# A change to a kernel

A Trainium2 kernel in Tile for eight cores. Each change is traced through the code before it is run; then its result is given, and at the end why.

## The inputs

From the reference program:

~~~python
kernel_name = 'mk_seq_postln_d1_jaxref_r8_92af12'
~~~

The reference program's inputs, by name, type and shape, before any split over the cores:

~~~text
L0_attn_x: bfloat16 [8, 1024, 128]
L0_attn_gamma: bfloat16 [128]
L0_attn_beta: bfloat16 [128]
L0_attn_f_in_w: bfloat16 [512, 128]
L0_attn_f_conv_w: bfloat16 [256, 1, 4]
L0_attn_f_conv_b: bfloat16 [256]
L0_attn_f_xproj_w: bfloat16 [40, 256]
L0_attn_f_dt_w: bfloat16 [256, 8]
L0_attn_f_dt_b: bfloat16 [256]
L0_attn_f_A_log: bfloat16 [256, 16]
L0_attn_f_D: bfloat16 [256]
L0_attn_f_out_w: bfloat16 [128, 256]
L0_attn_b_in_w: bfloat16 [512, 128]
L0_attn_b_conv_w: bfloat16 [256, 1, 4]
L0_attn_b_conv_b: bfloat16 [256]
L0_attn_b_xproj_w: bfloat16 [40, 256]
L0_attn_b_dt_w: bfloat16 [256, 8]
L0_attn_b_dt_b: bfloat16 [256]
L0_attn_b_A_log: bfloat16 [256, 16]
L0_attn_b_D: bfloat16 [256]
L0_attn_b_out_w: bfloat16 [128, 256]
L0_ffn_Wg: bfloat16 [128, 8]
L0_ffn_bg: bfloat16 [8]
L0_ffn_W0: bfloat16 [8, 128, 512]
L0_ffn_b0: bfloat16 [8, 512]
L0_ffn_W1: bfloat16 [8, 128, 512]
L0_ffn_b1: bfloat16 [8, 512]
L0_ffn_W2: bfloat16 [8, 512, 128]
L0_ffn_b2: bfloat16 [8, 128]
~~~

## The kernel

This version passes the check below. Parts that the changes do not touch are left out, as marked.

~~~python
import concourse.bass as bass
import concourse.tile as tile
from concourse import mybir
F32 = mybir.dt.float32
FR = mybir.dt.float32r
BF = mybir.dt.bfloat16
HF = mybir.dt.float16
ACT = mybir.ActivationFunctionType
ALU = mybir.AluOpType
AX = mybir.AxisListType
EPS = 1e-5
T = 1024
K = 512
def input_shard_spec():
    return {"L0_attn_x": (("core_a", "core_b", "hbm"), None, None)}
def kernel(tc, ins, outs):
    nc = tc.nc
    out = outs[0]
    x = ins["L0_attn_x"]
    dirs = ("f", "b")
    def P_(d, name):
        return ins["L0_attn_%s_%s" % (d, name)]
    with (
        tc.sbuf_pool(name="const", bufs=1) as cp,
        tc.tile_pool(name="dram", bufs=1, space=bass.MemoryType.DRAM) as dp,
    ):
        ps_ctx = tc.psum_pool(name="ps", bufs=1)
        pp = ps_ctx.__enter__()
        mm_ctx = tc.psum_pool(name="psm", bufs=1)
        cur = [mm_ctx.__enter__(), dict(tag="mm", bufs=2)]
        def mmt(shape, dtype, name):
            return cur[0].tile(shape, dtype, name=name, **cur[1])
        psq_ctx = tc.psum_pool(name="psq", bufs=1)
# ... lines 34 to 40 stand in the diff
                 "b": [("b0", ins["L0_ffn_b0"][:].rearrange("e (c p) -> (e c) p", p=128), 32),
                       ("b1", ins["L0_ffn_b1"][:].rearrange("e (c p) -> (e c) p", p=128), 32)]}
        for d in dirs:
            for nm in ("conv_b", "dt_b", "D"):
                vlist[d].append((d + nm, P_(d, nm)[:].rearrange("(h p) -> h p", h=2), 2))
            NV = sum(n for _, _, n in vlist[d])
            vec[d] = cp.tile([NV, 128], BF, name="vec" + d)
            r0 = 0
# ... lines 49 to 79 stand in the diff
        W2 = cp.tile([128, 8, 4, 128], BF, name="W2")
        ones = cp.tile([128, 128], BF, name="ones")
        nc.vector.memset(ones[:], 1.0)
        mhalf = cp.tile([128, 8], F32, name="mhalf")
        nc.vector.memset(mhalf[:], -0.5)
# ... lines 85 to 90 stand in the diff
        nc.vector.tensor_copy(out=ident32[:], in_=ident[:])
        xhi = cp.tile([128, T + 6], HF, name="xhi")
        xlo = cp.tile([128, T + 6], HF, name="xlo")
        for t in (xhi, xlo):
            nc.gpsimd.memset(t[:, 0:3], 0.0)
            nc.gpsimd.memset(t[:, T + 3:T + 6], 0.0)
        r = cp.tile([128, 8, 128], F32, name="r")
        vecT, aneg, dgD, outwT, chi, clo, zwT, xpT, dtT, hst = {}, {}, {}, {}, {}, {}, {}, {}, {}, {}
        c_dram = {(d, q): dp.tile([16, K], F32, name="cd%s%d" % (d, q)) for d in dirs for q in range(2)}
        u32, sz, dt, duT, BT = {}, {}, {}, {}, {}
        def col(nm, i=0):
            d, r0 = rows[nm]
# ... lines 103 to 190 stand in the diff
            pz = []
            for h in range(2):
                ps2 = mmt([128, 512], F32, "psz") if late else pq.tile([128, 512], F32, name="psz", tag="Q%d" % h)
                pz.append(ps2)
                for k, xt in enumerate((xhi, xlo)):
                    nc.tensor.matmul(ps2[:], lhsT=zwT[d][:, h, :], rhs=xt[:, 3 + q * K:3 + q * K + K], start=(k == 0), stop=(k == 1))
            yield
            for h in range(2):
                if late:
                    nc.scalar.copy(out=sz[(d, q)][:, h, :], in_=pz[h][:])
                else:
                    nc.scalar.activation(out=sz[(d, q)][:, h, :], in_=pz[h][:], func=ACT.Silu)
# ... lines 203 to 247 stand in the diff
                ps2 = mmt([128, K], F32, "psd")
                pd.append(ps2)
# ... lines 250 to 279 stand in the diff
                pass
        def norm(wp, src, dst, n, tag):
            st = wp.tile([128, n, 6], F32, name="st" + tag, bufs=1)
            mv = wp.tile([128, n, 2], F32, name="mv" + tag, bufs=1)
            for c in range(n):
                nc.vector.bn_stats(out=st[:, c, :], in_=src[:, c, :])
            for c in range(n):
                nc.vector.bn_aggr(out=mv[:, c, :], in_=st[:, c, :])
            rs = wp.tile([128, n], F32, name="rs" + tag, bufs=1)
            nc.vector.tensor_scalar_add(rs[:], mv[:, :, 1], EPS)
            nc.gpsimd.tensor_tensor(out=rs[:], in0=rs[:], in1=mhalf[:, 0:n], op=ALU.pow)
            yield
            for c in range(n):
                nc.vector.tensor_scalar(out=dst[:, c, :], in0=src[:, c, :], scalar1=mv[:, c, 0:1], scalar2=rs[:, c:c + 1],
                                        op0=ALU.subtract, op1=ALU.mult)
        Wg32 = cp.tile([128, 8], F32, name="Wg32")
        nc.vector.tensor_copy(out=Wg32[:], in_=Wg[:])
        xTs, wgts, accs = {}, {}, {}
        def gating(th, gp):
            def tg(t):
                return dict(bufs=1) if gp is cp else dict(tag=t, bufs=1 if t == "dg" else 2)
            c0 = th * 4
            x1 = gp.tile([128, 4, 128], F32, name="x1%d" % th, **tg("chi"))
            yield from norm(gp, r[:, c0:c0 + 4, :], x1, 4, "a%d" % th)
            yield
            tp = mmt([128, 4, 128], F32, "tp1")
            for c in range(4):
                nc.tensor.transpose(tp[:, c, :], x1[:, c, :], ident32[:])
            yield
            xT32 = gp.tile([128, 4, 128], F32, name="xT32%d" % th, **tg("clo"))
            nc.scalar.copy(out=xT32[:], in_=tp[:])
            xT = xTs[th] = gp.tile([128, 4, 128], HF, name="xT%d" % th, **tg("clo"))
            nc.scalar.copy(out=xT[:], in_=tp[:])
            yield
            lg = mmt([128, 4, 8], F32, "lg")
            for c in range(4):
                nc.tensor.matmul(lg[:, c, :], lhsT=xT32[:, c, :], rhs=Wg32[:], start=True, stop=True)
            yield
            ls = gp.tile([128, 4, 8], F32, name="ls%d" % th, bufs=1)
            nc.vector.tensor_tensor(out=ls[:], in0=lg[:], in1=bgB[:].unsqueeze(1).to_broadcast([128, 4, 8]), op=ALU.add)
            mx = gp.tile([128, 4, 8], F32, name="mx%d" % th, bufs=1)
            rep = gp.tile([128, 4, 8], F32, name="rep%d" % th, bufs=1)
            for c in range(4):
                nc.vector.max(out=mx[:, c, :], in_=ls[:, c, :])
            sm = gp.tile([128, 4, 1], F32, name="sm%d" % th, bufs=1)
            nc.vector.tensor_tensor(out=sm[:], in0=mx[:, :, 0:1], in1=mx[:, :, 1:2], op=ALU.add)
            nc.vector.memset(mx[:, :, 2:8], 3.0e38)
            e1 = gp.tile([128, 4, 8], F32, name="e1%d" % th, bufs=1)
            nc.vector.scalar_tensor_tensor(out=e1[:], in0=ls[:], scalar=2.0, in1=sm[:].to_broadcast([128, 4, 8]),
                                           op0=ALU.mult, op1=ALU.subtract)
            nc.scalar.activation(out=e1[:], in_=e1[:], func=ACT.Tanh, scale=0.5)
            for c in range(4):
                nc.vector.match_replace(out=rep[:, c, :], in_to_replace=mx[:, c, :], in_values=ls[:, c, :], imm_value=-3.0e38)
            nc.vector.tensor_tensor(out=rep[:], in0=rep[:], in1=ls[:], op=ALU.not_equal)
            yield
            nc.vector.scalar_tensor_tensor(out=e1[:], in0=e1[:], scalar=1.0, in1=rep[:], op0=ALU.add, op1=ALU.mult)
            wgt = wgts[th] = gp.tile([128, 4, 8], F32, name="wgt%d" % th, bufs=1)
            nc.vector.tensor_scalar_mul(wgt[:], e1[:], 0.5)
            wb = gp.tile([128, 4, 8], BF, name="wb%d" % th, bufs=1)
            nc.vector.tensor_copy(out=wb[:], in_=wgt[:])
            yield
            tw = mmt([8, 4, 128], BF, "tw")
# ... lines 342 to 348 stand in the diff
            for c in range(4):
                nc.tensor.matmul(pb[:, c, :], lhsT=wT[:, c, :], rhs=b2[:], start=True, stop=True)
            yield
# ... lines 352 to 382 stand in the diff
            yield 2
            yield from zproj("b", 0)
            yield from stage("b", 0)
            yield 3
            nc.sync.dma_start(out=W1[:], in_=ins["L0_ffn_W1"][:, :, :].rearrange("e p h -> p e h"))
            yield
            nc.sync.dma_start(out=W0[:], in_=ins["L0_ffn_W0"][:, :, :].rearrange("e p h -> p e h"))
            yield
            nc.sync.dma_start(out=W2[:], in_=ins["L0_ffn_W2"][:, :, :].rearrange("e (c p) k -> p e c k", p=128))
            yield
            while 2 not in done:
                yield
            yield from gating(1, cp)
            yield 4
        phases = [("f", 0, True), ("f", 1, False), ("b", 1, True), ("b", 0, False)]
        pairs = [(ph, np_) for ph in range(4) for np_ in range(8)]
        state = {}
        yps = {}
        mt = {}
        cnt = [0]
        def diag(i):
            ph, np_ = pairs[i]
# ... lines 405 to 411 stand in the diff
            else:
                for c in range(4):
                    for j in range(2):
                        nc.scalar.activation(out=Dg[:, c, :, j], in_=ident[:], func=ACT.Copy, scale=BT[key][:, c, n + j:n + j + 1])
            return Dg
        def qmm(i, h, Dg):
            key = phases[pairs[i][0]][0:2]
            Q = pq.tile([128, K, 2], F32, name="Q%d" % h, tag="Q%d" % h)
            for c in range(4):
                nc.tensor.matmul(Q[:, c * 128:(c + 1) * 128, :].rearrange("p t j -> p (t j)"), lhsT=duT[key][:, c, h * 128:(h + 1) * 128],
                                 rhs=Dg[:, c, :, :].rearrange("p t j -> p (t j)"), start=True, stop=True)
            return Q
        def ymm(i, j):
            ph, np_ = pairs[i]
            key = phases[ph][0:2]
            if np_ == 0 and j == 0:
                yps[ph] = [pp.tile([128, K], F32, name="y%d" % h, tag="y%d" % h) for h in range(2)]
                for h in range(2):
                    nc.tensor.matmul(yps[ph][h][:], lhsT=dgD[key[0]][:, h, :], rhs=u32[key][:, h, :], start=True, stop=False)
            for h in range(2):
                nc.tensor.matmul(yps[ph][h][:], lhsT=identr[:], rhs=mt[(i, j)][:, h, :], start=False, stop=(np_ == 7 and j == 1))
        ygs = {}
        done = set()
        pos = {}
        def finish_y(ph):
            key = phases[ph][0:2]
            yg = ygs[ph] = wp.tile([128, 2, K], F32, name="yg", bufs=1)
            for h in range(2):
                nc.vector.tensor_tensor(out=yg[:, h, :], in0=yps[ph][h][:], in1=sz[key][:, h, :], op=ALU.mult)
        def finish_o(ph):
            d, q = phases[ph][0:2]
            po = pos[ph] = mmt([128, 4, 128], F32, "po")
            ygv = ygs[ph][:].rearrange("k h (p c) -> k h c p", c=4)
            for c in range(4):
                for h in range(2):
                    nc.tensor.matmul(po[:, c, :], lhsT=ygv[:, h, c, :], rhs=outwT[d][:, h, :], start=(h == 0), stop=(h == 1))
        def finish_r(ph):
            d, q = phases[ph][0:2]
            done.add(ph)
            nc.vector.tensor_tensor(out=r[:, q * 4:q * 4 + 4, :], in0=pos[ph][:], in1=r[:, q * 4:q * 4 + 4, :], op=ALU.add)
        As = {}
        def exps(i, h):
            ph, np_ = pairs[i]
            d, q = key = phases[ph][0:2]
            for j in range(2):
                n = np_ * 2 + j
                a = As[(i, h, j)] = wp.tile([128, K], F32, name="a", bufs=8)
                nc.scalar.activation(out=a[:], in_=dt[key][:, h, :], func=ACT.Exp, scale=aneg[d][:, h, n:n + 1])
        Cbs = {}
        def cload(g):
            ph, np_ = pairs[g * 2]
            key = phases[ph][0:2]
            Cbs[g] = wp.tile([128, 4, K], F32, name="Cb", bufs=2)
            nc.sync.dma_start(out=Cbs[g][:], in_=c_dram[key][np_ * 2:np_ * 2 + 4, :].unsqueeze(0).to_broadcast([128, 4, K]))
        LAG = 2
        NP = len(pairs)
        gen = background()
        marks = [0]
        quota = 0.0
        def pump(n):
            for _ in range(n):
                v = next(gen, None)
                if v is not None:
                    marks[0] = v
        ms = tc.manual_schedule()
        ms.__enter__()
        cload(0)
        Dgs = {0: diag(0)}
        hq = []
        exps(0, 0)
        exps(0, 1)
        Dgs[1] = diag(1)
        def step(i):
            if i < NP and i % 2 == 0 and i // 2 + 1 < NP // 2:
                need = pairs[i + 2][0]
                while marks[0] < need:
                    pump(1)
                cload(i // 2 + 1)
            if i < NP:
                ph, np_ = pairs[i]
                d, q, first = phases[ph]
                Hs = [wp.tile([128, 2, K], F32, name="H", bufs=6) for j in range(2)]
            for h in range(2):
                if i < NP:
                    Q = qmm(i, h, Dgs[i])
                    for j in range(2):
                        n = np_ * 2 + j
                        a = As[(i, h, j)]
                        init = 0.0 if first else hst[d][:, n, h:h + 1]
                        H = Hs[j]
                        if d == "f":
                            nc.vector.tensor_tensor_scan(out=H[:, h, :], data0=a[:], data1=Q[:, :, j], initial=init, op0=ALU.mult, op1=ALU.add)
                        else:
                            nc.vector.tensor_tensor_scan(out=H[:, h, ::-1], data0=a[:, ::-1], data1=Q[:, ::-1, j], initial=init, op0=ALU.mult, op1=ALU.add)
# ... lines 506 to 509 left out
                if h == 0:
                    for hd, n, H in hq:
                        e = K - 1 if hd == "f" else 0
                        nc.scalar.copy(out=hst[hd][:, n, :], in_=H[:, :, e])
                    hq.clear()
                if h == 1:
                    if i + 2 < NP:
                        Dgs[i + 2] = diag(i + 2)
                    if i < NP:
                        for j in range(2):
                            n = np_ * 2 + j
                            H = Hs[j]
                            if first:
                                hq.append((d, n, H))
                            m = wp.tile([128, 2, K], FR, name="m", bufs=5)
                            eng = nc.vector if cnt[0] % 16 == 15 else nc.gpsimd
                            cnt[0] += 1
                            eng.tensor_tensor(out=m[:], in0=H[:], in1=Cbs[i // 2][:, n % 4, :].unsqueeze(1).to_broadcast([128, 2, K]), op=ALU.mult)
# ... lines 528 to 539 left out
        ms.__exit__(None, None, None)
        every, mine = {}, {}
        for th in range(2):
            every[th] = wp.tile([128, 8, 4, 128], BF, name="every%d" % th, tag="Cb")
            mine[th] = wp.tile([128, 4, 128], BF, name="mine%d" % th, tag="dtT", bufs=2)
        ov = out[:, :, :].rearrange("r (q p c) d -> q p r c d", p=128, c=4)
        psq_ctx.__exit__(None, None, None)
        mm_ctx.__exit__(None, None, None)
        psg_ctx = tc.psum_pool(name="psg", bufs=1)
        pg_ = psg_ctx.__enter__()
        cur[:] = [pg_, dict(tag="gt", bufs=1)]
        G = {}
        chunks = [(th, e, c) for th in (1, 0) for e in range(8) for c in range(4)]
        hgs, pys = {}, {}
        def updown(k):
            th, e, c = chunks[k]
            xr = xTs[th][:].rearrange("p c k -> p (c k)")
            G[k] = [pg_.tile([128, 512], F32, name=nm, bufs=nb) for nm, nb in (("pg", 2), ("ph", 3))]
            nc.tensor.matmul(G[k][0][:], lhsT=W1[:, e, c * 128:(c + 1) * 128], rhs=xr, start=True, stop=True)
            nc.tensor.matmul(G[k][1][:], lhsT=W0[:, e, c * 128:(c + 1) * 128], rhs=xr, start=True, stop=True)
        def glu(k):
            th, e, c = chunks[k]
            if c == 0:
                hgs[(th, e)] = wp.tile([128, 4, 512], HF, name="hg", tag="H", bufs=6)
            hg = hgs[(th, e)]
            sg = wp.tile([128, 512], HF, name="sg", tag="a", bufs=8)
            nc.scalar.activation(out=sg[:], in_=G[k][0][:], func=ACT.Silu, bias=col("b1", e * 4 + c))
            if c == 1 or (c == 0 and e % 3 == 0):
                hb = wp.tile([128, 512], HF, name="hb", tag="a", bufs=8)
                nc.scalar.activation(out=hb[:], in_=G[k][1][:], func=ACT.Identity, bias=col("b0", e * 4 + c))
                nc.gpsimd.tensor_tensor(out=hg[:, c, :], in0=hb[:], in1=sg[:], op=ALU.mult)
            else:
                nc.vector.scalar_tensor_tensor(out=hg[:, c, :], in0=G[k][1][:], scalar=col("b0", e * 4 + c), in1=sg[:],
                                               op0=ALU.add, op1=ALU.mult)
        def proj(k):
            if not 0 <= k - 4 < len(chunks):
                return
            th, e, t = chunks[k - 4]
            if t == 0:
                pys[(th, e)] = pp.tile([128, 4, 128], F32, name="py", tag="y%d" % (e % 2))
            for c in range(4):
                nc.tensor.matmul(pys[(th, e)][:, t, :], lhsT=hgs[(th, e)][:, c, t * 128:(t + 1) * 128], rhs=W2[:, e, c, :],
                                 start=(c == 0), stop=(c == 3))
        def combine(k):
            if k < 8 or k % 4 != 0 or k - 8 >= len(chunks):
                return
            th, e, _ = chunks[k - 8]
            ty = wp.tile([128, 4, 128], F32, name="ty", tag="a", bufs=8)
            nc.vector.tensor_tensor(out=ty[:], in0=pys[(th, e)][:], in1=wgts[th][:, :, e:e + 1].to_broadcast([128, 4, 128]), op=ALU.mult)
            (nc.vector if e == 7 else nc.gpsimd).tensor_tensor(out=accs[th][:], in0=accs[th][:], in1=ty[:], op=ALU.add)
        def finish(th):
            yield from norm(wp, accs[th][:], mine[th], 4, "b%d" % th)
            yield
            with tc.collective(replica_groups=[list(range(8))], shared_outs=[every[th][:]], sems=1) as cc:
                (recv,) = cc.sems
                cc.remote_dma_broadcast_einops(every[th][:], mine[th][:], remote_sem=recv, repeat="R p c k -> S p R c k")
                for _ in range(6 if th == 1 else 0):
                    yield
                cc.wait_inc(recv, 16, acquire=[every[th][:]])
            for rr in range(8):
                (nc.sync, nc.scalar)[rr % 2 if th == 0 else 0].dma_start(out=ov[th][:, rr, :, :], in_=every[th][:, rr, :, :])
        EN = mybir.EngineType
        ms = tc.manual_schedule(engines={EN.PE, EN.Activation, EN.DVE, EN.Pool})
        ms.__enter__()
# ... lines 604 to 608 left out
        for k in range(len(chunks) + 9):
# ... lines 610 to 617 left out
            if k == 4:
                step(NP + 3)
                side.append(gating(0, wp))
            if k == 42:
                side.append(finish(1))
            if k % 2 == 0 and side and next(side[0], 0) == 0:
                side.pop(0)
        ms.__exit__(None, None, None)
        run(finish(0))
        psg_ctx.__exit__(None, None, None)
        scan_ctx.__exit__(None, None, None)
        ps_ctx.__exit__(None, None, None)
~~~

## The check

Each version is built for the chip and then run in the instruction-level simulator with its race detector on. The run must end, and the outputs must be finite and agree with the reference within bounds. A version can fail by a data race, a semaphore race, a deadlock, NaN or inf, wrong values, a read of memory that it has not written, or a refusal by the build. The simulator fills memory that was never written with NaN and refuses most reads of bytes that still belong to an earlier tile. Tile gives a tile its slot at its first write; tiles of one tag take their slots in the order in which the code first writes them, while other ready work may be reordered; a deadlock over slots is found when the kernel is built.

## Change 1, to the kernel above

~~~diff
--- before.py
+++ after.py
@@ -34,7 +34,6 @@
         pq = psq_ctx.__enter__()
         X = [cp.tile([128, 4, 128], BF, name="X%d" % q) for q in range(2)]
         xv = x[0].rearrange("(q p c) d -> q p c d", p=128, c=4)
-        nc.sync.dma_start(out=X[0][:], in_=xv[0])
         inw, cw, xpw, dtw, alog, outw, vec, rows = {}, {}, {}, {}, {}, {}, {}, {}
         vlist = {"f": [("gamma", ins["L0_attn_gamma"][:].rearrange("(h p) -> h p", h=1), 1),
                        ("beta", ins["L0_attn_beta"][:].rearrange("(h p) -> h p", h=1), 1)],
@@ -49,31 +48,54 @@
             for nm, ap, n in vlist[d]:
                 rows[nm] = (d, r0)
                 r0 += n
-        qs_ = {"f": (nc.scalar, nc.sync), "b": (nc.sync, nc.sync)}
-        for d in dirs:
-            e0, e1 = qs_[d]
             inw[d] = cp.tile([128, 4, 128], BF, name="inw" + d)
-            e0.dma_start(out=inw[d][:], in_=P_(d, "in_w")[:, :].rearrange("(c p) k -> p c k", p=128))
             cw[d] = cp.tile([128, 2, 4], BF, name="cw" + d)
-            e1.dma_start(out=cw[d][:], in_=P_(d, "conv_w")[:, 0, :].rearrange("(h p) j -> p h j", p=128))
-            for i, (nm, ap, n) in enumerate(vlist[d]):
-                r0 = rows[nm][1]
-                (e0, e1)[i % 2].dma_start(out=vec[d][r0:r0 + n, :], in_=ap)
-            if d == "f":
-                nc.sync.dma_start(out=X[1][:], in_=xv[1])
             xpw[d] = cp.tile([40, 256], BF, name="xpw" + d)
-            e1.dma_start(out=xpw[d][:], in_=P_(d, "xproj_w")[:, :])
             dtw[d] = cp.tile([128, 2, 8], BF, name="dtw" + d)
-            e0.dma_start(out=dtw[d][:], in_=P_(d, "dt_w")[:, :].rearrange("(h p) r -> p h r", p=128))
             alog[d] = cp.tile([128, 2, 16], BF, name="alog" + d)
-            e1.dma_start(out=alog[d][:], in_=P_(d, "A_log")[:, :].rearrange("(h p) n -> p h n", p=128))
             outw[d] = cp.tile([128, 256], BF, name="outw" + d)
-            e1.dma_start(out=outw[d][:], in_=P_(d, "out_w")[:, :])
         Wg = cp.tile([128, 8], BF, name="Wg")
+        bgB = cp.tile([128, 8], BF, name="bgB")
+        b2 = cp.tile([8, 128], BF, name="b2")
+        def ld(eng, what, d=None):
+            if what == "X":
+                eng.dma_start(out=X[d][:], in_=xv[d])
+            elif what == "inw":
+                eng.dma_start(out=inw[d][:], in_=P_(d, "in_w")[:, :].rearrange("(c p) k -> p c k", p=128))
+            elif what == "cw":
+                eng.dma_start(out=cw[d][:], in_=P_(d, "conv_w")[:, 0, :].rearrange("(h p) j -> p h j", p=128))
+            elif what == "xpw":
+                eng.dma_start(out=xpw[d][:], in_=P_(d, "xproj_w")[:, :])
+            elif what == "dtw":
+                eng.dma_start(out=dtw[d][:], in_=P_(d, "dt_w")[:, :].rearrange("(h p) r -> p h r", p=128))
+            elif what == "alog":
+                eng.dma_start(out=alog[d][:], in_=P_(d, "A_log")[:, :].rearrange("(h p) n -> p h n", p=128))
+            elif what == "outw":
+                eng.dma_start(out=outw[d][:], in_=P_(d, "out_w")[:, :])
+            elif what == "vec":
+                for nm, ap, n in vlist[d]:
+                    r0 = rows[nm][1]
+                    eng.dma_start(out=vec[d][r0:r0 + n, :], in_=ap)
+        pro = tc.manual_schedule()
+        pro.__enter__()
+        ld(nc.sync, "X", 0)
+        ld(nc.scalar, "inw", "f")
+        ld(nc.sync, "cw", "f")
+        ld(nc.scalar, "xpw", "f")
+        ld(nc.sync, "vec", "f")
+        ld(nc.scalar, "dtw", "f")
+        ld(nc.scalar, "alog", "f")
+        ld(nc.sync, "X", 1)
+        ld(nc.sync, "inw", "b")
+        ld(nc.sync, "cw", "b")
+        ld(nc.sync, "alog", "b")
+        ld(nc.sync, "outw", "f")
+        ld(nc.sync, "vec", "b")
+        ld(nc.sync, "xpw", "b")
+        ld(nc.sync, "dtw", "b")
+        ld(nc.sync, "outw", "b")
         nc.sync.dma_start(out=Wg[:], in_=ins["L0_ffn_Wg"][:, :])
-        bgB = cp.tile([128, 8], BF, name="bgB")
         nc.sync.dma_start(out=bgB[:], in_=ins["L0_ffn_bg"][:].unsqueeze(0).to_broadcast([128, 8]))
-        b2 = cp.tile([8, 128], BF, name="b2")
         nc.sync.dma_start(out=b2[:], in_=ins["L0_ffn_b2"][:, :])
         W0 = cp.tile([128, 8, 512], BF, name="W0")
         W1 = cp.tile([128, 8, 512], BF, name="W1")
@@ -85,6 +107,11 @@
         ident = cp.tile([128, 128], BF, name="ident")
         nc.gpsimd.affine_select(out=ident[:], in_=ones[:], pattern=[[-1, 128]], compare_op=ALU.is_equal,
                                 fill=0.0, base=0, channel_multiplier=1)
+        warm = pq.tile([128, 512], F32, name="warm", tag="Q1")
+        def heat(n):
+            for _ in range(n):
+                nc.tensor.matmul(warm[:, 0:128], lhsT=ones[:], rhs=ones[:], start=True, stop=True)
+        heat(30)
         identr = cp.tile([128, 128], FR, name="identr")
         nc.vector.tensor_copy(out=identr[:], in_=ident[:])
         ident32 = cp.tile([128, 128], F32, name="ident32")
@@ -103,88 +130,89 @@
             return vecT[d][:, r0 + i:r0 + i + 1]
         scan_ctx = tc.sbuf_pool(name="scan", bufs=2)
         wp = scan_ctx.__enter__()
-        wc = [0]
-        def wmt(shape, dtype, name):
-            wc[0] += 1
-            return pp.tile(shape, dtype, name=name, tag="y%d" % (wc[0] % 2))
-        def weights(d):
-            vps = wmt([128, vec[d].shape[0]], BF, "vps")
+        psw, wts = {}, {}
+        def w_vec(d):
             n = vec[d].shape[0]
+            vps = pq.tile([128, n], BF, name="vps", tag="Q0") if d == "f" else mmt([128, n], BF, "vps")
             nc.tensor.transpose(vps[:], vec[d][:], ident[0:n, 0:n])
             vecT[d] = cp.tile([128, n], F32, name="vecT" + d)
             nc.vector.tensor_copy(out=vecT[d][:], in_=vps[:])
-            yield
+        def w_alloc(d):
             chi[d] = wp.tile([128, 2, 4, 128], HF, name="chi", bufs=2)
             clo[d] = wp.tile([128, 2, 4, 128], BF, name="clo", bufs=2)
             zwT[d] = wp.tile([128, 2, 128], BF, name="zwT", bufs=2)
-            for h in range(2):
-                dg = wp.tile([128, 4, 128], BF, name="dg", bufs=1)
-                nc.vector.tensor_tensor(out=dg[:], in0=ident[:].unsqueeze(1).to_broadcast([128, 4, 128]),
-                                        in1=cw[d][:, h, :].unsqueeze(2).to_broadcast([128, 4, 128]), op=ALU.mult)
-                ps = wmt([128, 512], F32, "psw")
-                nc.tensor.matmul(ps[:], lhsT=inw[d][:, h, :], rhs=dg[:].rearrange("p a b -> p (a b)"), start=True, stop=True)
-                nc.scalar.copy(out=chi[d][:, h, :, :].rearrange("p a b -> p (a b)"), in_=ps[:])
-                nc.vector.tensor_tensor(out=clo[d][:, h, :, :].rearrange("p a b -> p (a b)"), in0=ps[:],
-                                        in1=chi[d][:, h, :, :].rearrange("p a b -> p (a b)"), op=ALU.subtract)
-                yield
-            tz = wmt([128, 2, 128], BF, "tz")
-            for h in range(2):
-                nc.tensor.transpose(tz[:, h, :], inw[d][:, 2 + h, :], ident[:])
-            nc.scalar.copy(out=zwT[d][:], in_=tz[:])
             xpT[d] = wp.tile([128, 2, 96], F32, name="xpT", bufs=2)
+            dtT[d] = wp.tile([8, 2, 128], FR, name="dtT", bufs=2)
+            aneg[d] = cp.tile([128, 2, 16], F32, name="aneg" + d)
+            dgD[d] = cp.tile([128, 2, 128], F32, name="dgD" + d)
+            outwT[d] = cp.tile([128, 2, 128], F32, name="owT" + d)
+            hst[d] = cp.tile([128, 16, 2], F32, name="hst" + d)
             nc.gpsimd.memset(xpT[d][:], 0.0)
-            tx = wmt([128, 2, 40], BF, "tx")
-            for h in range(2):
-                nc.tensor.transpose(tx[:, h, :], xpw[d][:, h * 128:(h + 1) * 128], ident[0:40, 0:40])
+        dgs = {}
+        def w_dg(d, h):
+            dg = dgs[(d, h)] = wp.tile([128, 4, 128], BF, name="dg", tag="a", bufs=8)
+            nc.vector.tensor_tensor(out=dg[:], in0=ident[:].unsqueeze(1).to_broadcast([128, 4, 128]),
+                                    in1=cw[d][:, h, :].unsqueeze(2).to_broadcast([128, 4, 128]), op=ALU.mult)
+        def w_psw(d, h):
+            ps = psw[(d, h)] = pp.tile([128, 512], F32, name="psw", tag="y%d" % h)
+            nc.tensor.matmul(ps[:], lhsT=inw[d][:, h, :], rhs=dgs[(d, h)][:].rearrange("p a b -> p (a b)"), start=True, stop=True)
+        def w_chi(d, h):
+            nc.scalar.copy(out=chi[d][:, h, :, :].rearrange("p a b -> p (a b)"), in_=psw[(d, h)][:])
+        def w_clo(d, h):
+            nc.vector.tensor_tensor(out=clo[d][:, h, :, :].rearrange("p a b -> p (a b)"), in0=psw[(d, h)][:],
+                                    in1=chi[d][:, h, :, :].rearrange("p a b -> p (a b)"), op=ALU.subtract)
+        def w_tr(d, wt):
+            wts[d] = wt
+            for h in range(2):
+                nc.tensor.transpose(wt[:, h * 128:(h + 1) * 128], inw[d][:, 2 + h, :], ident[:])
+            for h in range(2):
+                nc.tensor.transpose(wt[:, 256 + h * 128:384 + h * 128], outw[d][:, h * 128:(h + 1) * 128], ident[:])
+            for h in range(2):
+                nc.tensor.transpose(wt[:, 512 + h * 40:552 + h * 40], xpw[d][:, h * 128:(h + 1) * 128], ident[0:40, 0:40])
+            for h in range(2):
+                nc.tensor.transpose(wt[0:8, 640 + h * 128:768 + h * 128], dtw[d][:, h, :], ident[:])
+        def w_ev(d):
+            wt = wts[d]
+            tx = wt[:, 512:592].rearrange("p (h a) -> p h a", h=2)
             nc.scalar.copy(out=xpT[d][:, :, 0:8], in_=tx[:, :, 0:8])
             nc.scalar.copy(out=xpT[d][:, :, 32:96].rearrange("p h (a b) -> p h a b", a=2)[:, :, :, 0:16],
                            in_=tx[:, :, 8:40].rearrange("p h (a b) -> p h a b", a=2))
-            yield
-            dtT[d] = wp.tile([8, 2, 128], FR, name="dtT", bufs=2)
-            td = wmt([8, 2, 128], BF, "td")
-            for h in range(2):
-                nc.tensor.transpose(td[:, h, :], dtw[d][:, h, :], ident[:])
-            nc.vector.tensor_copy(out=dtT[d][:], in_=td[:])
-            aneg[d] = cp.tile([128, 2, 16], F32, name="aneg" + d)
-            nc.scalar.activation(out=aneg[d][:], in_=alog[d][:], func=ACT.Exp)
+            nc.scalar.copy(out=dtT[d][:].rearrange("p h k -> p (h k)"), in_=wt[0:8, 640:896])
+            nc.scalar.copy(out=zwT[d][:].rearrange("p h k -> p (h k)"), in_=wt[:, 0:256])
+            nc.scalar.copy(out=outwT[d][:].rearrange("p h k -> p (h k)"), in_=wt[:, 256:512])
+        def w_misc(d):
             nc.vector.tensor_scalar_mul(aneg[d][:], aneg[d][:], -1.0)
-            dgD[d] = cp.tile([128, 2, 128], F32, name="dgD" + d)
             for h in range(2):
                 nc.vector.tensor_scalar_mul(dgD[d][:, h, :], ident32[:], col(d + "D", h))
-            outwT[d] = cp.tile([128, 2, 128], F32, name="owT" + d)
-            to = wmt([128, 2, 128], BF, "to")
-            for h in range(2):
-                nc.tensor.transpose(to[:, h, :], outw[d][:, h * 128:(h + 1) * 128], ident[:])
-            nc.scalar.copy(out=outwT[d][:], in_=to[:])
-            hst[d] = cp.tile([128, 16, 2], F32, name="hst" + d)
-            yield
-        def ln(q):
-            st = wp.tile([128, 4, 6], F32, name="st")
-            mv = wp.tile([128, 4, 2], F32, name="mv")
+        lns, mv_, xh_, tp_ = {}, {}, {}, {}
+        def ln_stat(q):
+            st = wp.tile([128, 4, 6], F32, name="st", bufs=2)
+            mv = mv_[q] = wp.tile([128, 4, 2], F32, name="mv", bufs=2)
             for c in range(4):
                 nc.vector.bn_stats(out=st[:, c, :], in_=X[q][:, c, :])
+            for c in range(4):
                 nc.vector.bn_aggr(out=mv[:, c, :], in_=st[:, c, :])
-            rstd = wp.tile([128, 4], F32, name="rstd")
+            rstd = lns[q] = wp.tile([128, 4], F32, name="rstd", bufs=2)
             nc.vector.tensor_scalar_add(rstd[:], mv[:, :, 1], EPS)
             nc.gpsimd.tensor_tensor(out=rstd[:], in0=rstd[:], in1=mhalf[:, 0:4], op=ALU.pow)
-            yield
-            xh = wp.tile([128, 4, 128], F32, name="xh", bufs=1)
-            for c in range(4):
-                nc.vector.tensor_scalar(out=xh[:, c, :], in0=X[q][:, c, :], scalar1=mv[:, c, 0:1], scalar2=rstd[:, c:c + 1],
+        def ln_xh(q):
+            xh = xh_[q] = wp.tile([128, 4, 128], F32, name="xh", bufs=1)
+            for c in range(4):
+                nc.vector.tensor_scalar(out=xh[:, c, :], in0=X[q][:, c, :], scalar1=mv_[q][:, c, 0:1], scalar2=lns[q][:, c:c + 1],
                                         op0=ALU.subtract, op1=ALU.mult)
-            tp = mmt([128, 4, 128], F32, "tp")
-            for c in range(4):
-                nc.tensor.transpose(tp[:, c, :], xh[:, c, :], ident32[:])
-            yield
+        def ln_tp(q, tp):
+            tp_[q] = tp
+            for c in range(4):
+                nc.tensor.transpose(tp[:, c, :], xh_[q][:, c, :], ident32[:])
+        def ln_ev(q):
             sl = slice(3 + q * K, 3 + q * K + K)
             x32 = wp.tile([128, K], F32, name="x32", bufs=1)
-            nc.scalar.activation(out=xhi[:, sl].rearrange("k (p c) -> k c p", c=4), in_=tp[:], func=ACT.Identity,
+            nc.scalar.activation(out=xhi[:, sl].rearrange("k (p c) -> k c p", c=4), in_=tp_[q][:], func=ACT.Identity,
                                  scale=col("gamma"), bias=col("beta"))
-            nc.vector.tensor_scalar(out=x32[:].rearrange("k (p c) -> k c p", c=4), in0=tp[:],
+            nc.vector.tensor_scalar(out=x32[:].rearrange("k (p c) -> k c p", c=4), in0=tp_[q][:],
                                     scalar1=col("gamma"), scalar2=col("beta"), op0=ALU.mult, op1=ALU.add)
             nc.vector.tensor_sub(out=xlo[:, sl], in0=x32[:], in1=xhi[:, sl])
             nc.gpsimd.tensor_scalar_mul(r[:, q * 4:q * 4 + 4, :], X[q][:], 2.0)
-            yield
         pend = []
         def zproj(d, q, late=True):
             sz[(d, q)] = wp.tile([128, 2, K], F32, name="sz", bufs=3)
@@ -203,45 +231,66 @@
             if late:
                 pend.append(sz[(d, q)])
             yield
-        def stage(d, q, bg=True):
+        def s_alloc(d, q):
             key = (d, q)
             u32[key] = wp.tile([128, 2, K], F32, name="u32", bufs=2)
             dt[key] = wp.tile([128, 2, K], F32, name="dt", bufs=2)
             duT[key] = wp.tile([128, 4, 256], FR, name="duT", bufs=2)
             BT[key] = wp.tile([128, 4, 16], F32, name="BT", bufs=3)
+        def s_conv(d, q, h, ps, part):
+            k = 0
+            for wt, xt in ((chi, xhi), (clo, xhi), (chi, xlo)):
+                for j in range(4):
+                    o = 3 + q * K + (j - 3 if d == "f" else 3 - j)
+                    if k in part:
+                        nc.tensor.matmul(ps[:], lhsT=wt[d][:, h, j, :], rhs=xt[:, o:o + K], start=(k == 0), stop=(k == 11))
+                    k += 1
+        def s_u(d, q, h, ps):
+            nc.scalar.activation(out=u32[(d, q)][:, h, :], in_=ps[:], func=ACT.Silu, bias=col(d + "conv_b", h))
+        def s_psx(d, q, ps):
+            for h in range(2):
+                nc.tensor.matmul(ps[:], lhsT=xpT[d][:, h, :], rhs=u32[(d, q)][:, h, :], start=(h == 0), stop=(h == 1))
+        def s_xev(d, q, ps, e):
+            xr = wp.tile([8, K], FR, name="xr", tag="xh", bufs=1)
+            bc = wp.tile([96, K], F32, name="bc", tag="x32", bufs=1)
+            for o, i in ((xr[:], ps[0:8, :]), (bc[:], ps[:])):
+                if e == "act":
+                    nc.scalar.copy(out=o, in_=i)
+                else:
+                    nc.vector.tensor_copy(out=o, in_=i)
+            nc.sync.dma_start(out=c_dram[(d, q)][:], in_=bc[64:80, :])
+            return xr, bc
+        def s_dt(d, q, h, ps):
+            nc.scalar.activation(out=dt[(d, q)][:, h, :], in_=ps[:], func=ACT.Softplus, bias=col(d + "dt_b", h))
+        def s_pb(d, q, pb, bc):
+            for c in range(4):
+                nc.tensor.transpose(pb[:, c, :], bc[32:48, c * 128:(c + 1) * 128], ident32[32:48, 32:48])
+        def s_du(d, q, h, du):
+            nc.vector.tensor_mul(out=du[:, h, :], in0=dt[(d, q)][:, h, :], in1=u32[(d, q)][:, h, :])
+        def s_pt(h, du, pt):
+            for c in range(4):
+                nc.tensor.matmul(pt[:, c, :], lhsT=du[:, h, c * 128:(c + 1) * 128], rhs=identr[:], start=True, stop=True)
+        def stage(d, q):
+            key = (d, q)
+            s_alloc(d, q)
             pu = []
             for h in range(2):
                 ps = mmt([128, 512], F32, "psu")
                 pu.append(ps)
-                k = 0
-                for j in range(4):
-                    o = 3 + q * K + (j - 3 if d == "f" else 3 - j)
-                    for wt, xt in ((chi, xhi), (chi, xlo), (clo, xhi)):
-                        nc.tensor.matmul(ps[:], lhsT=wt[d][:, h, j, :], rhs=xt[:, o:o + K], start=(k == 0), stop=(k == 11))
-                        k += 1
-                        if k == 6:
-                            yield
+                s_conv(d, q, h, ps, range(0, 6))
                 yield
-            for h in range(2):
-                nc.scalar.activation(out=u32[key][:, h, :], in_=pu[h][:], func=ACT.Silu, bias=col(d + "conv_b", h))
+                s_conv(d, q, h, ps, range(6, 12))
+                yield
+            for h in range(2):
+                s_u(d, q, h, pu[h])
             while pend:
                 t = pend.pop()
                 nc.scalar.activation(out=t[:], in_=t[:], func=ACT.Silu)
-            if not bg:
-                yield from zproj(d, q, False)
             yield
             ps = mmt([96, K], F32, "psx")
-            for h in range(2):
-                nc.tensor.matmul(ps[:], lhsT=xpT[d][:, h, :], rhs=u32[key][:, h, :], start=(h == 0), stop=(h == 1))
-            yield
-            xr = wp.tile([8, K], FR, name="xr", tag="xh", bufs=1)
-            nc.scalar.copy(out=xr[:], in_=ps[0:8, :])
-            bc = wp.tile([96, K], F32, name="bc", tag="x32", bufs=1)
-            if bg:
-                nc.scalar.copy(out=bc[:], in_=ps[:])
-            else:
-                nc.vector.tensor_copy(out=bc[:], in_=ps[:])
-            nc.sync.dma_start(out=c_dram[key][:], in_=bc[64:80, :])
+            s_psx(d, q, ps)
+            yield
+            xr, bc = s_xev(d, q, ps, "act")
             yield
             pd = []
             for h in range(2):
@@ -250,30 +299,23 @@
                 nc.tensor.matmul(ps2[:], lhsT=dtT[d][:, h, :], rhs=xr[:], start=True, stop=True)
             yield
             for h in range(2):
-                nc.scalar.activation(out=dt[key][:, h, :], in_=pd[h][:], func=ACT.Softplus, bias=col(d + "dt_b", h))
+                s_dt(d, q, h, pd[h])
             yield
             pb = mmt([128, 4, 16], F32, "pb")
-            for c in range(4):
-                nc.tensor.transpose(pb[:, c, :], bc[32:48, c * 128:(c + 1) * 128], ident32[32:48, 32:48])
+            s_pb(d, q, pb, bc)
             du = wp.tile([128, 2, K], FR, name="du", bufs=1)
             for h in range(2):
-                nc.vector.tensor_mul(out=du[:, h, :], in0=dt[key][:, h, :], in1=u32[key][:, h, :])
+                s_du(d, q, h, du)
             nc.vector.tensor_copy(out=BT[key][:], in_=pb[:])
             yield
             pts = []
-            for c2 in range(2):
-                pt = mmt([128, 2, 256], F32, "pt")
+            for h in range(2):
+                pt = mmt([128, 4, 128], F32, "pt")
                 pts.append(pt)
-                for c in range(2):
-                    for h in range(2):
-                        t0 = (c2 * 2 + c) * 128
-                        nc.tensor.matmul(pt[:, c, h * 128:(h + 1) * 128], lhsT=du[:, h, t0:t0 + 128], rhs=identr[:], start=True, stop=True)
-            yield
-            for c2 in range(2):
-                if bg or c2 == 0:
-                    nc.scalar.copy(out=duT[key][:, c2 * 2:c2 * 2 + 2, :], in_=pts[c2][:])
-                else:
-                    nc.vector.tensor_copy(out=duT[key][:, c2 * 2:c2 * 2 + 2, :], in_=pts[c2][:])
+                s_pt(h, du, pt)
+            yield
+            for h in range(2):
+                nc.scalar.copy(out=duT[key][:, :, h * 128:(h + 1) * 128], in_=pts[h][:])
             yield
         def run(g):
             for _ in g:
@@ -342,7 +384,7 @@
             for c in range(4):
                 nc.tensor.transpose(tw[:, c, :], wb[:, c, :], ident[:])
             yield
-            wT = gp.tile([8, 4, 128], BF, name="wT%d" % th, **tg("dg"))
+            wT = gp.tile([8, 4, 128], BF, name="wT%d" % th, **tg("dtT"))
             nc.scalar.copy(out=wT[:], in_=tw[:])
             yield
             pb = mmt([128, 4, 128], F32, "pb")
@@ -352,31 +394,89 @@
             acc = accs[th] = gp.tile([128, 4, 128], F32, name="acc%d" % th, **tg("chi"))
             nc.vector.tensor_tensor(out=acc[:], in0=pb[:], in1=x1[:], op=ALU.add)
             yield
-        l0, l1 = ln(0), ln(1)
-        next(l0)
-        w = weights("f")
-        next(w)
-        next(w)
-        next(l0)
-        next(w)
-        next(l0)
-        st0 = stage("f", 0, False)
-        next(st0)
-        next(st0)
-        run(w)
-        next(l1)
-        next(l1)
-        for _ in range(2):
-            next(st0)
-        run(l1)
-        wb_ = weights("b")
-        next(wb_)
-        next(wb_)
-        run(st0)
-        run(wb_)
+        scr = wp.tile([128, 1], F32, name="scr", bufs=1)
+        ln_stat(0)
+        w_alloc("f")
+        w_alloc("b")
+        w_dg("f", 0)
+        w_dg("f", 1)
+        w_psw("f", 0)
+        w_psw("f", 1)
+        w_chi("f", 0)
+        w_chi("f", 1)
+        w_vec("f")
+        ln_xh(0)
+        heat(4)
+        ln_tp(0, mmt([128, 4, 128], F32, "tp"))
+        w_clo("f", 0)
+        w_clo("f", 1)
+        ln_ev(0)
+        w_tr("f", pq.tile([128, 896], BF, name="wt", tag="Q0"))
+        w_ev("f")
+        heat(4)
+        for d in dirs:
+            nc.scalar.activation(out=aneg[d][:], in_=alog[d][:], func=ACT.Exp)
+        key = ("f", 0)
+        s_alloc("f", 0)
+        pu = [mmt([128, 512], F32, "psu"), mmt([128, 512], F32, "psu")]
+        s_conv("f", 0, 0, pu[0], range(12))
+        ln_stat(1)
+        w_dg("b", 0)
+        w_dg("b", 1)
+        ln_xh(1)
+        w_psw("b", 0)
+        w_psw("b", 1)
+        tq = pq.tile([128, 2, 4, 128], F32, name="tq", tag="Q1")
+        ln_tp(1, tq[:, 0, :, :])
+        s_u("f", 0, 0, pu[0])
+        w_chi("b", 0)
+        w_chi("b", 1)
+        s_conv("f", 0, 1, pu[1], range(12))
+        s_u("f", 0, 1, pu[1])
+        ln_ev(1)
+        w_clo("b", 0)
+        w_clo("b", 1)
+        w_misc("f")
+        psx = mmt([96, K], F32, "psx")
+        s_psx("f", 0, psx)
+        nc.scalar.activation(out=scr[:], in_=ident32[:, 0:1], func=ACT.Softplus)
+        xr, bc = s_xev("f", 0, psx, "dve")
+        sz[key] = wp.tile([128, 2, K], F32, name="sz", bufs=3)
+        pz = pq.tile([128, 2, K], F32, name="pz", tag="Q0")
+        pd = pq.tile([128, 2, K], F32, name="pd", tag="Q1")
+        for k, xt in enumerate((xhi, xlo)):
+            nc.tensor.matmul(pz[:, 0, :], lhsT=zwT["f"][:, 0, :], rhs=xt[:, 3:3 + K], start=(k == 0), stop=(k == 1))
+        for h in range(2):
+            nc.tensor.matmul(pd[:, h, :], lhsT=dtT["f"][:, h, :], rhs=xr[:], start=True, stop=True)
+            s_dt("f", 0, h, pd[:, h, :])
+        pb = mmt([128, 4, 16], F32, "pb")
+        s_pb("f", 0, pb, bc)
+        for k, xt in enumerate((xhi, xlo)):
+            nc.tensor.matmul(pz[:, 1, :], lhsT=zwT["f"][:, 1, :], rhs=xt[:, 3:3 + K], start=(k == 0), stop=(k == 1))
+        nc.vector.tensor_copy(out=BT[key][:], in_=pb[:])
+        nc.vector.tensor_copy(out=sz[key][:, 0, :], in_=pz[:, 0, :])
+        pend.append(sz[key])
+        nc.scalar.activation(out=scr[:], in_=ident32[:, 0:1], func=ACT.Exp)
+        du = wp.tile([128, 2, K], FR, name="du", bufs=1)
+        pts = []
+        for h in range(2):
+            s_du("f", 0, h, du)
+            pt = mmt([128, 4, 128], F32, "pt")
+            pts.append(pt)
+            s_pt(h, du, pt)
+        for h in range(2):
+            nc.vector.tensor_copy(out=duT[key][:, :, h * 128:(h + 1) * 128], in_=pts[h][:])
+        nc.vector.tensor_copy(out=sz[key][:, 1, :], in_=pz[:, 1, :])
+        pro.__exit__(None, None, None)
         def background():
             yield from stage("f", 1)
             yield 1
+            w_vec("b")
+            w_tr("b", mmt([128, 896], BF, "wt"))
+            yield
+            w_ev("b")
+            w_misc("b")
+            yield
             yield from zproj("f", 1)
             yield from zproj("b", 1)
             yield from stage("b", 1)
@@ -405,7 +505,7 @@
             key = phases[ph][0:2]
             n = np_ * 2
             Dg = wp.tile([128, 4, 128, 2], FR, name="Dg", bufs=3)
-            if np_ in ((1, 2, 4, 5, 6, 7) if ph < 3 else (1, 4, 6)):
+            if i < 2 or np_ in ((1, 2, 4, 5, 6, 7) if ph < 3 else (1, 4, 6)):
                 for j in range(2):
                     nc.gpsimd.affine_select(out=Dg[:, :, :, j], in_=BT[key][:, :, n + j:n + j + 1].to_broadcast([128, 4, 128]),
                                             pattern=[[0, 4], [-1, 128]], compare_op=ALU.is_equal, fill=0.0, base=0, channel_multiplier=1)
~~~

### Trace

1. Hunks in order.
 - X[0] load moves. All small loads go through `ld` inside `pro = tc.manual_schedule()`.
 - `heat` writes new PSUM tile `warm`, tag Q1.
 - `weights`/`ln` become `w_*`/`ln_*`: `psw` on y0/y1; `vps` and `wt` on Q0 (d="f") or mm (d="b"); `dg` moves to tag "a", bufs=8.
 - `stage` is split into `s_*`; the conv term order changes; `pt` becomes one tile per h.
 - `wT` moves from tag "dg" to "dtT".
 - The prologue is written straight-line, with `tq`/`pd` on Q1, `pz` on Q0 and `scr`.
 - `background` gains the b weights and two yields.
 - `diag` uses `affine_select` for i < 2.

2. Is every load still issued? For f: X0, inw, cw, xpw, vec, dtw, alog, outw. For b: X1, inw, cw, alog, vec, xpw, dtw, outw. Wg, bgB and b2 remain. `"vec"` walks all of `vlist[d]` with offsets from `rows`, so each row of `vec[d]` is written before `w_vec` transposes it.

3. With program order fixed, a cycle needs a tile whose first write precedes, in the text, the last access of the tile it replaces. Q1: `warm` is last written by the second `heat(4)`, after `w_ev("f")`. `tq` is first written by `ln_tp(1, ...)`, later, and read by `ln_ev(1)`. `pd` is written after that and read by `s_dt`. The first Q of `qmm` comes after `pro.__exit__`. The order runs backward throughout.

4. Q0: `vps` is read by the `vecT` copy in `w_vec("f")`, then `wt`, read by `w_ev("f")`, then `pz`, whose last read is `nc.vector.tensor_copy(out=sz[key][:, 1, :], ...)`. `wt` is 896 × 2 = 1792 B, inside one 2 KiB bank; `pz`, `pd` and `tq` are 4096 B, the size of the existing `[128, K, 2]` tile. Banks: y 2, mm 2, Q0 2, Q1 2 make 8, all that PSUM has.

5. y0/y1: `w_psw("f", h)`, then `w_chi`, then `w_clo("f", h)`, which stands before `w_psw("b", h)`. The b pair is read by `w_chi("b")` and `w_clo("b")`, before any `yps`. No reader follows its successor.

6. mm has two slots. Trips: tp takes A, pu0 B, pu1 A (tp is last read in `ln_ev(0)`, above), psx B after `s_u(...0)`, pb A after `s_u(...1)`, pt0 B after `s_xev`, pt1 A after the BT copy. The `duT` copies free both. Each release is printed before the write that needs it.

7. SBUF tags. xh: xh0 (read by `ln_tp(0)`), xh1 (read by `ln_tp(1)`), then xr. x32: two `ln_ev` tiles, then bc, read by the DMA and `s_pb` before stage f1 writes another. "a": four `dg` tiles of 1024 B in 2048 B slots, eight of them, all consumed by `w_psw`. No slot blocks.

8. Can `wT` on "dtT" starve `mine`? The order of first writes is dtT f, dtT b, wT0, mine1, mine0. wT0 takes f's slot, last read by the `psd` matmul of f,1. mine1 takes b's. mine0 takes wT0's, whose `pb` matmuls run in gating(0), finished before `finish(1)` because `side` is popped in order. All are 1024 B per partition.

9. `wt` contents: zwT columns 0:256, outwT 256:512, xproj 512:592, dt rows 0:8 columns 640:896. `w_ev` reads exactly these. The unwritten rows 8:128 of 640:896 and the gap 592:640 are read by nobody. The outputs are BF in a BF tile with unit step, even lengths and byte offsets 0, 256, 512, 768, 1024, 1104, 1280, 1536, all multiples of 4, so the two-slot word writes of 2-byte transposes described in the Trainium skill's "PSUM — Partial Sum Buffer" land in place. The xpT columns outside the copies get zero from the memset in `w_alloc`.

10. Are operands ready on first use? `ln_ev(0)` needs gamma and beta: `w_vec("f")` is earlier. `s_conv("f", 0, ...)` reads columns q*K+j, 0 to 514: columns 0:3 by memset, 3:515 by `ln_ev(0)`. `s_psx` needs xpT from `w_ev("f")`. `aneg` is exponentiated for both d, then negated in `w_misc`; that for b runs in background before `yield 2`, and phase 2 `exps` come after that mark. `vecT["b"]` is made by `w_vec("b")` before stage b1 uses `col("bconv_b")`, and zwT b before `zproj("b", 1)`.

11. `sz[("f",0)]` now holds raw z. It sits in `pend`, and stage f1 applies Silu before `yield 1`, which phase 1 forces. `finish_y(0)` comes at the end of phase 0, past that mark; its call site is left out, but the need loop runs two pairs earlier.

12. Values. The conv sums the same 12 products, k = 0 with start and k = 11 with stop, and `part` in two ranges covers 0 to 11. `pt[:, c, :]` is the transpose of `du[:, h, c*128:...]`, copied to `duT[:, :, h*128:...]`, the same layout `qmm` reads. `Dg` from `affine_select` places BT on the diagonal as for np_=1, with no PSUM operand on GpSimd.

13. PSUM collisions: `s_dt` h=0 reads bank 0 of `pd` while TensorE writes bank 1. ACT and DVE reads of one `psw` bank are a pair that Tile serializes. PE's `pz[:, 1, :]` and the DVE read of `pz[:, 0, :]` are in different banks.

14. `Wg32`'s copy now stands in the ordered region ahead of `ln_stat(0)`. DVE waits for the Wg DMA, which waits on nothing computed: slower, not stuck. `scr` and `warm` are written and never read; the writers are in order on one engine.

15. The two added yields move background work against `finish_o`, which shares mm. stage f1 yields 12 times before and after (4 + 8), so mark 1 is unmoved. Later writes that reuse the slot of `dt` f0 come two pumps later, away from the early-write cycle. The alignment of `po` with `pu` or `pz` rests on left-out pump lines and cannot be settled.

16. Weighed: every new tile in the prologue closes on a printed release. The riskiest new accesses are the shared Q0/Q1 chains, closed by `ln_ev(1)` before `pd` and `w_ev("f")` before `pz`. What remains is a possible slot deadlock from the shifted background. The forecast is a pass.

Verdict before the run: it passes the check (chance of passing: 77 in 100).

### Result

The version passed the check.

## Why change 1 passed

A near version deadlocked:

~~~text
concourse.bass_interp.DeadlockException: Deadlock detected!
Tile vps_260 (needed by I-261, InstMatmult from kernel.py::137) is waiting for a slot of tag 'y0' of pool 'ps' (bufs=1); all of that tag's slots are held by psw_254.
If the tiles on a line above must be live at the same time, raise bufs= for their tag or give some of them another tag.
Core 0, ins I-263, InstTensorCopy from kernel.py::139 deadlocked waiting for instruction I-261, InstMatmult from kernel.py::137 to complete in instruction I-263
Core 0, ins I-265, InstTensorScalarPtr from kernel.py::201 deadlocked waiting for instruction I-263, InstTensorCopy from kernel.py::139 to start in instruction I-265
[cut]
~~~

From that version to this one:

~~~diff
--- before.py
+++ after.py
@@ -134,5 +134,5 @@
         def w_vec(d):
             n = vec[d].shape[0]
-            vps = pp.tile([128, n], BF, name="vps", tag="y0") if d == "f" else mmt([128, n], BF, "vps")
+            vps = pq.tile([128, n], BF, name="vps", tag="Q0") if d == "f" else mmt([128, n], BF, "vps")
             nc.tensor.transpose(vps[:], vec[d][:], ident[0:n, 0:n])
             vecT[d] = cp.tile([128, n], F32, name="vecT" + d)
~~~

The place most easily broken is `w_vec("f")`. It runs after `w_psw("f", 0)` has filled y0 and before `w_clo("f", 0)`, whose `in0=psw[(d, h)][:]` is the last read of that tile. So `vps` must not need y0. The line that ensures this is `vps = pq.tile([128, n], BF, name="vps", tag="Q0") if d == "f" else ...`: `warm` is on Q1, so nothing holds Q0 at that point.

The near version put `vps` on tag y0. Its message says `vps_260` waits for y0 (bufs=1), held by `psw_254`; the tag makes that the h = 0 tile. The transpose I-261 cannot write, so the vecT copy I-263 cannot complete, and I-265 waits for I-263. I-265 comes from line 201, which by the hunk headers is the `tensor_scalar` of `ln_xh`, here the call `ln_xh(0)`. The rest of the message is cut, but the code closes the circle: `w_clo("f", 0)`, the read that would free y0, stands later on the same VectorE queue.

The deciding rule comes from the code and the message: in the ordered region under `tc.manual_schedule()`, a tile's first write must not stand ahead of the last read of the tile whose slot it takes when that read has to wait, through its engine's order, for that write. The ordered region fixes VectorE's order, so VectorE cannot jump ahead to that read.

On a chip. No chip run of this version is shown, and a pass in the simulator leaves that open.

The trace in hindsight. The forecast was right. Step 3 set the deciding rule; step 4 put `vps` first on Q0, and step 5 found `w_clo("f", h)` ahead of `w_psw("b", h)`, with "No reader follows its successor". It did not single out `vps` as the tile that could not have lived on y0, and step 16 names the later tiles of the Q0/Q1 chains instead. Step 1 overstates one thing: the loads of `Wg`, `bgB` and `b2` stay direct `nc.sync.dma_start` calls and do not go through `ld`, which changes nothing in the forecast. The counts recompute: 8 banks, a 1792 B `wt`, 12 yields in `stage`, conv columns 0 to 514. Steps 11 and 15 rest partly on left-out lines; the pass settles that the shifted background does not deadlock on the mm slots.

To carry over. When a change puts a new PSUM tile on a bufs=1 tag inside an ordered region, check that the previous tile's last read stands earlier in the code than the new tile's first write, especially when that read is on an engine whose queue also waits for the new tile.
